# A change to a kernel

A Trainium2 kernel in Tile for eight cores. Each change is traced through the code before it is run; then its result is given, and at the end why.

## The inputs

From the reference program:

~~~python
kernel_name = 'mk_seq_postln_d1_jaxref_r4_19c1e3'
~~~

The reference program's inputs, by name, type and shape, before any split over the cores:

~~~text
L0_attn_x: bfloat16 [4, 1024, 512]
L0_attn_w_qkv: bfloat16 [512, 6144]
L0_attn_w_o: bfloat16 [2048, 512]
L0_ffn_router_w: bfloat16 [32, 512]
L0_ffn_e_bias: bfloat16 [32]
L0_ffn_W_gate: bfloat16 [32, 512, 256]
L0_ffn_W_up: bfloat16 [32, 512, 256]
L0_ffn_W_down: bfloat16 [32, 256, 512]
L0_ffn_shared_gate: bfloat16 [512, 512]
L0_ffn_shared_up: bfloat16 [512, 512]
L0_ffn_shared_down: bfloat16 [512, 512]
~~~

## The kernel

This version passes the check below. Parts that the changes do not touch are left out, as marked.

~~~python
import numpy as np
import ml_dtypes
import concourse.bass as bass
import concourse.tile as tile
from concourse import mybir
_N_CORES = 8
F32 = mybir.dt.float32
BF = mybir.dt.bfloat16
I32 = mybir.dt.int32
U32 = mybir.dt.uint32
ALU = mybir.AluOpType
ACT = mybir.ActivationFunctionType
AX = mybir.AxisListType
GROUPS = [list(range(8))]
ALL8 = ("core_a", "core_b", "hbm")
B, S, D = 4, 1024, 512
NH, DH = 16, 128
E, K, I = 32, 4, 256
CAP = 160
RS_S = 0.703952253
RS_A = 2.38924456
RS_B = 3.0 / RS_S ** 2
RS_C = 0.5 * RS_S ** 3
SCALE_QK = 1.0 / float(np.sqrt(np.float32(DH)))
def input_shard_spec():
    return {
        "L0_ffn_W_gate": (ALL8, None, None),
        "L0_ffn_W_up": (ALL8, None, None),
        "L0_ffn_W_down": (ALL8, None, None),
    }
def _consts():
# ... lines 32 to 44 left out
    c["iota32"] = np.tile(np.arange(32, dtype=np.float32), (128, 1))
# ... lines 46 to 49 left out
    c["iota128"] = np.tile(np.arange(128, dtype=np.float32), (128, 1)).astype(bf)
    c["jrow"] = np.repeat((pj[:, None] == np.arange(4)[None, :]).astype(np.float32), 128, 1).astype(bf)
    c["pidx"] = np.arange(128, dtype=np.float32)[:, None]
    c["cbase"] = np.tile((e // 4 * 128).astype(np.float32), (128, 1))
# ... lines 54 to 70 left out
class _Sched:
    def __init__(self, caps):
        self.caps, self.used = dict(caps), {k: 0 for k in caps}
        self.eng = dict(P=0.0, V=0.0, A=0.0, G=0.0)
        self.now = 0.0
        self.dma = 0.0
        self.slots = [0, 1]
        self.freed = {}
        self.floor = 0.0
        self.slow = 1.0
    def xfer(self, dur):
        self.dma = max(self.dma, self.now + 0.6) + dur
        return self.dma + 0.7
    def get(self, tag, n=1):
        yield lambda: self.used[tag] + n <= self.caps[tag]
        self.used[tag] += n
        times = sorted(self.freed.get(tag, []))
        self.floor = max([self.floor] + times[:n])
        self.freed[tag] = times[n:]
    def get_slot(self):
        yield lambda: bool(self.slots)
        return self.slots.pop()
    def put_slot(self, slot):
        self.slots.append(slot)
    def put(self, tag, n=1):
        self.used[tag] -= n
        self.freed.setdefault(tag, []).extend([self.now] * n)
        assert self.used[tag] >= 0, tag
    def run(self, gens):
        n = len(gens)
        live, end, req = list(range(n)), [self.now] * n, [None] * n
        def step(i, back=None):
            self.now = end[i]
            self.floor = 0.0
            try:
                req[i] = next(gens[i])
            except StopIteration:
                live.remove(i)
            end[i] = max(end[i] if back is None else back, self.floor)
        for i in range(n):
            step(i)
        t = 0.0
        while live:
            best = None
            moved = False
            for i in list(live):
                r = req[i]
                if callable(r):
                    if not r():
                        continue
                    end[i] = max(end[i], t)
                    step(i)
                    moved = True
                    break
                names, dur, gap = r[:3]
                dur *= self.slow if names == "P" else 1.0
                e = min(names, key=lambda k: max(end[i] + gap, self.eng[k]))
                st = max(end[i] + gap, self.eng[e])
                key = max(end[i] + gap, t) if e == "A" else st
                if best is None or key < best[0] - 0.05:
                    best = (key, i, e, dur, st)
            if moved:
                continue
            assert best is not None, f"no step can run: {self.used}"
            key, i, e, dur, st = best
            t = max(t, key)
            back = end[i] if len(req[i]) > 3 else None
            end[i] = self.eng[e] = st + dur
            self.picked = e
            step(i, back)
def _seq(*parts):
    for p in parts:
        if callable(p):
            p = p()
        if p is not None:
            yield from p
def _until(cond):
    while not cond():
        yield cond
def kernel(tc: tile.TileContext, ins: dict, outs: list) -> None:
# ... lines 151 to 160 left out
    x1_dram = nc.dram_tensor("x1_all", [B * S, D], BF)
    y_dram = [nc.dram_tensor(f"y_all{i}", [E * CAP, D], BF) for i in range(3)]
    from contextlib import ExitStack
    with ExitStack() as st:
        cp = st.enter_context(tc.tile_pool(name="const", bufs=1))
        wp = st.enter_context(tc.tile_pool(name="wts", bufs=1))
        big = st.enter_context(tc.tile_pool(name="big", bufs=1))
        sm = st.enter_context(tc.tile_pool(name="small", bufs=2))
        keep = st.enter_context(tc.tile_pool(name="keep", bufs=1))
        psS = st.enter_context(tc.tile_pool(name="psS", bufs=2, space=bass.MemoryType.PSUM))
        psO = st.enter_context(tc.tile_pool(name="psO", bufs=1, space=bass.MemoryType.PSUM))
        psM = st.enter_context(tc.tile_pool(name="psM", bufs=2, space=bass.MemoryType.PSUM))
        def pipeline(slow):
            def cload(name, shape, dt, src=None):
                t = cp.tile(shape, dt, name="c_" + name)
                nc.sync.dma_start(out=t[:], in_=cd[name][:, :] if src is None else src)
                return t
            ident = cload("ident", [128, 128], BF)
            xn0 = big.tile([128, 8, D], BF, name="xn", tag="xn", bufs=2)
# ... lines 180 to 182 left out
            wq_sb = wp.tile([128, 4, 2, 256], BF, name="wq_sb")
# ... lines 184 to 186 left out
            xown = keep.tile([128, B, D], BF, name="xown")
            nc.scalar.dma_start(out=xown[:], in_=x[:, bass.ds(pid_act * 128, 128), :].rearrange("b p d -> p b d"))
            ones1 = cload("ones1", [128, 1], F32)
            wv_sb = big.tile([128, 4, 2048], BF, name="wv_sb", tag="wvx", bufs=1)
# ... lines 191 to 193 left out
            wo_sb = wp.tile([128, 16, D], BF, name="wo_sb")
# ... lines 195 to 197 left out
            rwn = big.tile([32, D], BF, name="rwn", tag="pr", bufs=8)
# ... lines 199 to 201 left out
            ebb = cp.tile([128, 32], BF, name="ebb")
            nc.sync.dma_start(out=ebb[:], in_=eb.rearrange("(o e) -> o e", o=1).broadcast_to([128, 32]))
            mhalf = cp.tile([128, 1], F32, name="mhalf")
# ... lines 205 to 218 left out
            rwT = wp.tile([128, 4, 32], BF, name="rwT")
            def load_router():
                yield from sc.get("pm")
                yield "P", 0.18, 0.0
                ps = psM.tile([128, 4, 32], BF, name="pm")
                for c in range(4):
                    nc.tensor.transpose(ps[:, c, :], rwn[:, c * 128:(c + 1) * 128], ident[:32, :32])
                yield "V", 0.13, 0.2
                nc.vector.tensor_copy(rwT[:], ps[:])
                sc.put("pm")
            def load_T(w, name, dst):
                yield from sc.get("xn")
                n = big.tile([128, 4, 512], BF, name="wnat", tag="xn", bufs=2)
                nc.sync.dma_start(out=n[:], in_=w.rearrange("(c p) d -> p c d", p=128))
                t = wp.tile([128, 4, 512], BF, name=name)
                for dk in range(4):
                    yield from sc.get("pm")
                    yield "P", 0.26, 6.0 if dk == 0 else 0.0
                    p = psM.tile([128, 512], BF, name="pm")
# ... lines 238 to 244 left out
            wd_sb = wp.tile([128, 4, 2, 512], BF, name="wd_sb")
            def load_experts():
                yield from sc.get("wvx")
                wgu = big.tile([128, 2, 4, 4, 256], BF, name="wgu", tag="wvx", bufs=1)
                wg_sb, wu_sb = wgu[:, 0], wgu[:, 1]
                for j in range(4):
                    nc.sync.dma_start(out=wg_sb[:, j], in_=wg[j].rearrange("(c p) i -> p c i", p=128))
                    nc.sync.dma_start(out=wu_sb[:, j], in_=wu[j].rearrange("(c p) i -> p c i", p=128))
                    nc.sync.dma_start(out=wd_sb[:, j], in_=wd[j].rearrange("(c p) d -> p c d", p=128))
                wexp.extend((wg_sb, wu_sb))
            carry = [keep.tile([32, 1], F32, name=f"carry{b}") for b in range(B + 1)]
            nc.vector.memset(carry[0][:], 0.0)
            dtab = keep.tile([128, 128], BF, name="dtab")
            nc.vector.memset(dtab[:], 0.0)
            wts_k, row_k, x1s_k = [], [], []
            xTs = [big.tile([128, 8, 4, 128], BF, name="xT", bufs=2) for b in range(1)]
            def ev():
                return nc.vector.tensor_copy if sc.picked == "V" else nc.scalar.copy
            def transpose_x0():
                xT = xTs[0]
                for n in range(8):
                    yield from sc.get("pm")
                    yield "P", 0.43, 12.0 if n == 0 else 0.0
                    p = psM.tile([128, 512], BF, name="pm")
                    for c in range(4):
                        nc.tensor.transpose(p[:, c * 128:(c + 1) * 128], xn0[:, n, c * 128:(c + 1) * 128], ident[:])
                    yield "VA", 0.33, 0.2
                    ev()(xT[:, n, :, :], p[:].rearrange("p (c t) -> p c t", c=4))
                    sc.put("pm")
            xoT = keep.tile([128, B, 4, 128], BF, name="xoT")
            def transpose_own():
                for b in range(B):
                    yield from sc.get("pm")
                    yield "P", 0.26, 0.0
                    p = psM.tile([128, 512], BF, name="pm")
                    for c in range(4):
                        nc.tensor.transpose(p[:, c * 128:(c + 1) * 128], xown[:, b, c * 128:(c + 1) * 128], ident[:])
                    yield "V", 0.33, 0.2
                    nc.vector.tensor_copy(xoT[:, b, :, :], p[:].rearrange("p (c t) -> p c t", c=4))
                    sc.put("pm")
            def gather_xT(b):
                yield from sc.get("xT")
                yield "G", 0.1, 0.3
                sc.xfer(2.9)
                xT = big.tile([128, 8, 4, 128], BF, name="xT", bufs=2)
                xTs.append(xT)
                with tc.collective(replica_groups=GROUPS, stream="x", shared_outs=[xT[:]], sems=1) as cc:
                    (s,) = cc.sems
                    inc = cc.remote_dma_broadcast_einops(xT[:], xoT[:, b], remote_sem=s, repeat="R p c f -> S p R c f")
                    cc.wait_inc(s, inc, acquire=[xT[:]])
            vT = big.tile([128, B, 2, 8, 128], F32, name="vT", bufs=1)
            def project_v():
                for c16 in range(16):
                    r, h = c16 // 2, c16 % 2
                    yield from sc.get("pm")
                    for c in range(4):
                        if c % 2 == 0:
                            yield "P", 0.53, max(0.0, 29.0 - sc.now) if c16 == 0 else 0.0
                        if c == 0:
                            p = psM.tile([128, 512], F32, name="pm")
                        nc.tensor.matmul(p[:].rearrange("p (b t) -> p b t", b=B), wv_sb[:, c, c16 * 128:(c16 + 1) * 128],
                                         xoT[:, :, c, :], start=(c == 0), stop=(c == 3))
                    yield ("VA", 0.60, 0.2, "on") if c16 < 15 else ("VA", 0.60, 0.2)
                    ev()(vT[:, :, h, r, :], p[:].rearrange("p (b t) -> p b t", b=B))
                    sc.put("pm")
                sc.put("wvx")
                done.add("v")
            qks = {}
            def project(b):
                xT = xTs[b]
                qks[b] = {}
                for h in range(2):
                    for s2 in (1, 0):
                        yield from sc.get("qk")
                        t = qks[b][h, s2] = big.tile([128, S], BF, name="qk", bufs=8)
                        for half in range(2):
                            yield from sc.get("pm")
                            for c in range(4):
                                if c % 2 == 0:
                                    yield "P", 0.53, (2.9 if b and h == 0 and s2 and not half and c == 0 else 0.0)
                                if c == 0:
                                    p = psM.tile([128, 512], F32, name="pm")
                                nc.tensor.matmul(p[:].rearrange("p (r t) -> p r t", r=4),
                                                 wq_sb[:, c, s2, h * 128:(h + 1) * 128],
                                                 xT[:, half * 4:(half + 1) * 4, c, :], start=(c == 0), stop=(c == 3))
                            yield ("VA", 0.60, 0.2, "on") if half == 0 else ("VA", 0.60, 0.2)
                            ev()(t[:, half * 512:(half + 1) * 512], p[:])
                            sc.put("pm")
                    done.add(("qk", b, h))
                sc.put("xT")
            def scores(b, h, qt):
                p = psS.tile([128, S], F32, name="S")
                for half in range(2):
                    nc.tensor.matmul(p[:, half * 512:(half + 1) * 512], qks[b][h, 0][:, qt * 128:(qt + 1) * 128],
                                     qks[b][h, 1][:, half * 512:(half + 1) * 512], start=True, stop=True)
                return p
            accs = []
            bank = psO.tile([128, 512], F32, name="bank")
            def small_ps(slot, p, n):
                o = 128 + 144 * slot
                return bank[:p, o:o + n]
            c4s, rsums = {}, {}
            def attend(b):
                c4 = c4s[b] = big.tile([128, 8, 4], BF, name="c4", bufs=2)
                rs = sm.tile([128, 2, 8], F32, name="rsum")
                rb = sm.tile([128, 2, 8], BF, name="rb")
                prs, cps = {}, {}
                def colsum(h, qt):
                    if qt == 0:
                        cps[h] = bank[:, 64 * h:64 * h + 64].rearrange("p (q k) -> p q k", q=8)
                    for kt in range(8):
                        nc.tensor.matmul(cps[h][:, qt, kt:kt + 1], prs[h, qt][:, kt * 128:(kt + 1) * 128],
                                         rb[:, h, qt:qt + 1], start=True, stop=True)
                    if qt == 7:
                        cs = sm.tile([128, 8], F32, name="cs")
                        nc.vector.reduce_sum(cs[:], cps[h].rearrange("p q k -> p k q"), axis=AX.X)
                        nc.vector.tensor_copy(c4[:, :, h], cs[:])
                        nc.vector.tensor_tensor(c4[:, :, 2 + h], cs[:], c4[:, :, h], op=ALU.subtract)
                def recip(h, qt):
                    with nc.allow_low_precision(reason="the reciprocal row sums are matmul operands"):
                        nc.vector.reciprocal(rb[:, h, qt:qt + 1], rs[:, h, qt:qt + 1])
                steps = [(h, qt) for h in range(2) for qt in range(8)]
                LAG = 3
                for i, (h, qt) in enumerate(steps):
                    if qt == 0:
                        yield from _until(lambda: ("qk", b, h) in done)
                        yield from sc.get("cps") if h == 0 else ()
                    yield "P", 0.70, 0.5
# ... lines 373 to 375 left out
                    pr = prs[h, qt] = big.tile([128, S], BF, name="pr", tag="pr", bufs=8)
                    if slow:
                        m = sm.tile([128, 1], F32, name="slow_m")
                        nc.vector.reduce_max(m[:], p[:], axis=AX.X)
                        nm = sm.tile([128, 1], F32, name="slow_nm")
                        nc.vector.tensor_scalar(nm[:], m[:], -SCALE_QK, None, op0=ALU.mult)
                        nc.scalar.activation(pr[:], p[:], ACT.Exp, bias=nm[:], scale=SCALE_QK, accum_out=rs[:, h, qt:qt + 1])
                    else:
                        nc.scalar.activation(pr[:], p[:], ACT.Exp, scale=SCALE_QK, accum_out=rs[:, h, qt:qt + 1])
                    sc.eng["A"] = max(sc.eng["A"], sc.now) + 1.1
                    if i >= LAG:
                        colsum(*steps[i - LAG])
                    if qt == 7:
                        sc.put("qk", 2)
                for i in range(LAG):
                    yield "P", 0.18, 0.9
# ... lines 392 to 396 left out
            def count_safe(b):
                yield "V", 0.49, 1.5
                rs = rsums[b]
                ok = sm.tile([128, 16], F32, name="ok")
                ok2 = sm.tile([128, 16], F32, name="ok2")
                cnt = sm.tile([128, 1], F32, name="okc")
# ... lines 403 to 406 left out
                acc = keep.tile([128, 4], F32, name=f"okacc{b}")
# ... lines 408 to 412 left out
            def exchange_c(b):
                yield from _until(lambda: b in rsums)
                c4 = c4s[b]
                yield from sc.get("pm")
                yield "P", 0.64, 0.8
                p = psM.tile([4, 8, 128], BF, name="pm")
# ... lines 419 to 421 left out
                cs = sm.tile([4, 8, 128], BF, name="csend", bufs=1)
# ... lines 423 to 426 left out
                crecv = sm.tile([4, 8, 128], BF, name="crecv")
# ... lines 428 to 433 left out
            def exchange_flags():
# ... lines 435 to 438 left out
                fs = sm.tile([4, 8, 8], BF, name="fsend", bufs=1)
# ... lines 440 to 442 left out
                frecv = sm.tile([4, 8, 8], BF, name="frecv", bufs=1)
# ... lines 444 to 448 left out
            def layernorm_stats(t):
                yield "V", 1.00, 0.13
                stt = sm.tile([128, 6], F32, name="bnst", bufs=4)
                nc.vector.bn_stats(stt[:], t)
                mv = sm.tile([128, 2], F32, name="bnmv", bufs=4)
                nc.vector.bn_aggr(mv[:], stt[:])
                ve = sm.tile([128, 1], F32, name="bnve", bufs=4)
                nc.vector.tensor_scalar(ve[:], mv[:, 1:2], 1e-5, None, op0=ALU.add)
                yield "V", 0.27, 0.13
                y = sm.tile([128, 1], F32, name="bny", bufs=4)
                sh = sm.tile([128, 1], I32, name="bnsh", bufs=4)
                nc.vector.tensor_scalar(sh[:], ve[:].bitcast(I32), 1, None, op0=ALU.logical_shift_right)
                nc.vector.tensor_scalar(y[:].bitcast(I32), sh[:], -1.0, float(0x5F1FFFF9), op0=ALU.mult, op1=ALU.add)
                for c in (RS_A, RS_B):
                    yield "V", 0.33, 0.13
                    z = sm.tile([128, 1], F32, name="bnz", bufs=4)
                    nc.vector.scalar_tensor_tensor(z[:], y[:], ve[:], y[:], op0=ALU.mult, op1=ALU.mult)
                    y2 = sm.tile([128, 1], F32, name="bny", bufs=4)
# ... lines 467 to 469 left out
                rs = sm.tile([128, 1], F32, name="bnrs", bufs=4)
                nc.vector.tensor_scalar(rs[:], y[:], RS_C, None, op0=ALU.mult)
                return mv, rs
            def tokens(b):
                yield from _until(lambda: b in crs and "v" in done)
                crecv = crs[b]
                yield from sc.get("pr", 2)
                vc = [big.tile([128, 8, 128], BF, name="vc", tag="pr", bufs=8) for _ in range(2)]
                yield from sc.get("pa")
                pa = psO.tile([128, 512], F32, name="pa")
                for i in range(5):
                    if i < 4:
                        h, half = i // 2, i % 2
                        yield from sc.get("pm")
                        yield "P", 0.37, max(0.0, ct[b] - sc.now) if i == 0 else 0.0
                        p = psM.tile([128, 4, 128], F32, name="pm")
                        nc.tensor.matmul(p[:], hsel[:, h, :], crecv[:, half * 4:(half + 1) * 4, :], start=True, stop=True)
# ... lines 487 to 495 left out
                sc.put("pr", 2)
                yield from _until(lambda: (b == 0 or b - 1 in placed) and (b < 2 or "row" in tks[b - 2]))
                yield "V", 0.60, 0.3
                t = sm.tile([128, D], F32, name="tsum", bufs=1)
# ... lines 500 to 503 left out
                nmr = sm.tile([128, 1], F32, name="x1nmr", bufs=1)
                nc.vector.scalar_tensor_tensor(nmr[:], mv[:, 0:1], -1.0, rs[:], op0=ALU.mult, op1=ALU.mult)
                x1h = sm.tile([128, D], BF, name="x1h")
                nc.scalar.activation(x1h[:], t[:], ACT.Identity, bias=nmr[:], scale=rs[:])
                x1 = keep.tile([128, D], F32, name=f"x1s{b}")
# ... lines 509 to 512 left out
                x1l = sm.tile([128, D], BF, name="x1l", bufs=1)
# ... lines 514 to 516 left out
                p = psM.tile([128, 8, 128], BF, name="pm")
# ... lines 518 to 522 left out
                x1T = keep.tile([128, 4, 128], BF, name=f"x1T{b}")
                nc.vector.tensor_copy(x1T[:], p[:, 0:4, :])
                x1lT = sm.tile([128, 4, 128], BF, name="x1lT", bufs=1)
# ... lines 526 to 533 left out
                ex = sm.tile([128, 32], F32, name="r_ex")
# ... lines 535 to 538 left out
                sc0 = sm.tile([128, 32], F32, name="r_sc0")
                nc.vector.reciprocal(sc0[:], ex[:])
                sx = sm.tile([128, 32], F32, name="r_sc")
                nc.vector.tensor_tensor(sx[:], sc0[:], ebb[:], op=ALU.add)
                v4 = sx[:].rearrange("p (g c) -> p g c", c=4)
                pr6 = sm.tile([128, 8, 6], F32, name="r_p6", bufs=1)
# ... lines 545 to 547 left out
                gs = sm.tile([128, 8], F32, name="r_gs")
                nc.vector.reduce_max(gs[:], pr6[:], axis=AX.X)
                yield "V", 0.95, 0.13
                g8 = sm.tile([128, 8], F32, name="r_g8")
                gi = sm.tile([128, 8], U32, name="r_gi")
                nc.vector.max(g8[:], gs[:])
                nc.vector.max_index(gi[:], g8[:], gs[:])
                g3 = sm.tile([128, 8, 3], F32, name="r_g3", bufs=1)
                nc.vector.tensor_tensor(g3[:], iota32[:, 0:8].unsqueeze(2).broadcast_to([128, 8, 3]),
                                        gi[:, 0:3].unsqueeze(1).broadcast_to([128, 8, 3]), op=ALU.is_equal)
                gm = sm.tile([128, 8], F32, name="r_gm")
                nc.vector.reduce_sum(gm[:], g3[:], axis=AX.X)
                mk = sm.tile([128, 32], F32, name="r_mk")
# ... lines 561 to 563 left out
                m8 = sm.tile([128, 8], F32, name="r_m8")
                mi = sm.tile([128, 8], U32, name="r_mi")
                nc.vector.max(m8[:], mk[:])
                nc.vector.max_index(mi[:], m8[:], mk[:])
                oh = keep.tile([128, 4, 32], BF, name=f"oh{b}")
# ... lines 569 to 576 left out
                cT = sm.tile([32, 128], BF, name="cT")
# ... lines 578 to 584 left out
                ei = keep.tile([128, 4], F32, name=f"ei{b}")
                nc.vector.tensor_copy(ei[:], mi[:, 0:4])
                tk["ei"] = ei
                ow = sm.tile([128, 4, 32], F32, name="r_ow", bufs=1)
                nc.vector.tensor_tensor(ow[:], oh[:], sc0[:].unsqueeze(1).broadcast_to([128, 4, 32]), op=ALU.mult)
                w4 = sm.tile([128, 4], F32, name="r_w4")
                nc.vector.reduce_sum(w4[:], ow[:], axis=AX.X)
                yield "V", 0.73, 0.13
                wsum = sm.tile([128, 1], F32, name="r_ws")
                nc.vector.reduce_sum(wsum[:], w4[:], axis=AX.X)
                nc.vector.tensor_scalar(wsum[:], wsum[:], 1e-20, None, op0=ALU.add)
                wr = sm.tile([128, 1], F32, name="r_wr")
                nc.vector.reciprocal(wr[:], wsum[:])
                wk = keep.tile([128, 4], F32, name=f"wk{b}")
# ... lines 599 to 601 left out
                slot = yield from sc.get_slot()
                yield "P", 0.64, max(0.0, sent + 0.6 - sc.now)
                p = small_ps(slot, 128, 128)
                for r in range(8):
# ... lines 606 to 611 left out
            def shared(b):
                yield from _until(lambda: b in placed and len(shT) == 3)
                tk = tks[b]
                sgT, suT, sdT = shT
                x1T = tk["x1T"]
                yield from sc.get("pr", 1)
                h = big.tile([128, 4, 128], BF, name="sh_h", tag="pr", bufs=8)
                for ik in range(4):
                    yield from sc.get("pm")
                    yield "P", 0.53, 0.0
                    pg = psM.tile([128, 2, 128], F32, name="pm")
                    for c in range(4):
                        nc.tensor.matmul(pg[:, 0, :], sgT[:, c, ik * 128:(ik + 1) * 128], x1T[:, c, :], start=(c == 0), stop=(c == 3))
                    for c in range(4):
                        nc.tensor.matmul(pg[:, 1, :], suT[:, c, ik * 128:(ik + 1) * 128], x1T[:, c, :], start=(c == 0), stop=(c == 3))
                    yield "A", 0.16, 0.2
                    th = sm.tile([128, 128], F32, name="sh_th", bufs=1)
                    nc.scalar.activation(th[:], pg[:, 0, :], ACT.Tanh, scale=0.5)
                    yield "V", 0.53, 0.2
                    tg = sm.tile([128, 128], F32, name="sh_tg", bufs=1)
                    nc.vector.scalar_tensor_tensor(tg[:], th[:], 1.0, pg[:, 0, :], op0=ALU.add, op1=ALU.mult)
                    nc.vector.scalar_tensor_tensor(h[:, ik, :], tg[:], 0.5, pg[:, 1, :], op0=ALU.mult, op1=ALU.mult)
                    sc.put("pm")
                yield from sc.get("pm")
                yield "P", 1.05, 0.2
                pd = psM.tile([128, 512], F32, name="pm")
                for ik in range(4):
                    nc.tensor.matmul(pd[:], h[:, ik, :], sdT[:, ik, :], start=(ik == 0), stop=(ik == 3))
                sc.put("pr", 1)
                yield "V", 0.60, 0.2
                nc.vector.tensor_tensor(tk["x1s"][:], pd[:], tk["x1s"][:], op=ALU.add)
                sc.put("pm")
                done.add(("sh", b))
            def exchange_tok(b, tk):
                call = big.tile([32, 8, 128], BF, name="call", bufs=2)
                with tc.collective(replica_groups=GROUPS, stream="t", shared_outs=[call[:]], sems=1) as cc:
                    (s,) = cc.sems
                    inc = cc.remote_dma_broadcast_einops(call[:], tk["cT"][:], remote_sem=s, repeat="R p f -> S p R f")
                    cc.wait_inc(s, inc, acquire=[call[:]])
                return call
            def exchange_x1(b, tk):
                xv = x1_dram[b * S:(b + 1) * S, :].rearrange("(r p) d -> p r d", p=128)
                with tc.collective(replica_groups=GROUPS, stream="v", shared_outs=[xv], sems=1) as cc:
                    (s,) = cc.sems
                    inc = cc.remote_dma_broadcast_einops(xv, tk["x1h"][:], remote_sem=s, repeat="R p f -> S p R f")
                    cc.wait_inc(s, inc, acquire=[xv])
            def rows(b):
                yield from _until(lambda: b in placed and (b == 0 or "row" in tks[b - 1]))
                tk, call = tks[b], calls[b]
                cnt = call[:, :, 127]
                yield "V", 0.55, 0.13
                tmp = sm.tile([32, 8], F32, name="p_tmp")
                pf = sm.tile([32, 1], F32, name="p_pf")
                tot = sm.tile([32, 1], F32, name="p_tot")
# ... lines 666 to 672 left out
                dg = sm.tile([32, 32], BF, name="p_dg")
                nc.vector.tensor_scalar(dg[:], ident[:32, :32], pf[:], None, op0=ALU.mult)
                compact = b >= 2 and not slow
                if compact:
                    yield "V", 0.27, 0.13
                    st = sm.tile([32, 1], F32, name="p_st", bufs=1)
                    nc.vector.tensor_scalar(st[:], carry[b][:], float(CAP), None, op0=ALU.min)
                    new = sm.tile([32, 1], BF, name="p_new", bufs=1)
# ... lines 681 to 686 left out
                    off = sm.tile([32, 1], F32, name="p_off", bufs=1)
                    nc.vector.tensor_tensor(off[:], pb[:], st[:], op=ALU.subtract)
                    ov = sm.tile([32, 1], F32, name="p_ov", bufs=1)
                    nc.vector.tensor_tensor(ov[:], pb[:], new[:], op=ALU.add)
                    sc.put_slot(slot)
                    ovb = sm.tile([32, 1], BF, name="p_ovb", bufs=1)
                    nc.vector.tensor_scalar(ovb[:], ov[:], 128.5, None, op0=ALU.is_gt)
                    dg2 = sm.tile([32, 32], BF, name="p_dg2", bufs=1)
# ... lines 695 to 697 left out
                    po = small_ps(slot, 1, 1)
                    nc.tensor.matmul(po[:], ovb[:], ones32[:, 0:1], start=True, stop=True)
                    yield "V", 0.06, 0.2
                    tk["over"] = sm.tile([1, 1], F32, name="p_over")
                    nc.vector.tensor_copy(tk["over"][:], po[:])
                    sc.put_slot(slot)
                slot = yield from sc.get_slot()
                yield "P", 0.27, 0.2
                pp = small_ps(slot, 128, 64)
                for k in range(4):
                    nc.tensor.matmul(pp[:, 0:32], upper[:], tk["oh"][:, k, :], start=(k == 0), stop=False)
                nc.tensor.matmul(pp[:, 0:32], ones32[:], dg[:], start=False, stop=True)
                if compact:
                    nc.tensor.matmul(pp[:, 32:64], ones32[:], dg2[:], start=True, stop=True)
                yield "V", 0.53, 0.2
                pm = sm.tile([128, 4, 32], F32, name="p_pm", bufs=1)
                nc.vector.tensor_tensor(pm[:], tk["oh"][:], pp[:, 0:32].unsqueeze(1).broadcast_to([128, 4, 32]), op=ALU.mult)
                p4 = sm.tile([128, 4], F32, name="p_p4")
                nc.vector.reduce_sum(p4[:], pm[:], axis=AX.X)
                yield "V", 1.1 if compact else 0.45, 0.0
                wv = keep.tile([128, 4], F32, name=f"wv{b}")
                nc.vector.scalar_tensor_tensor(wv[:], p4[:], float(CAP), tk["wk"][:], op0=ALU.is_le, op1=ALU.mult)
                rowf = sm.tile([128, 4], F32, name="p_rowf")
                if compact:
                    ob = sm.tile([128, 32], F32, name="p_ob", bufs=1)
                    nc.vector.tensor_tensor(ob[:], pp[:, 32:64], cbase[:], op=ALU.add)
                    nc.vector.tensor_tensor(pm[:], tk["oh"][:], ob[:].unsqueeze(1).broadcast_to([128, 4, 32]), op=ALU.mult)
                    nc.vector.reduce_sum(rowf[:], pm[:], axis=AX.X)
                    nc.vector.tensor_tensor(rowf[:], rowf[:], p4[:], op=ALU.add)
                else:
                    nc.vector.scalar_tensor_tensor(rowf[:], tk["ei"][:], float(CAP), p4[:], op0=ALU.mult, op1=ALU.add)
                sc.put_slot(slot)
                yield "V", 0.47, 0.13
                nc.vector.tensor_scalar(rowf[:], rowf[:], -1.0, float(E * CAP - 1), op0=ALU.add, op1=ALU.min)
                row = keep.tile([128, 4], I32, name=f"row{b}")
                nc.vector.tensor_copy(row[:], rowf[:])
                nc.vector.tensor_scalar(row[:], row[:], 0, E * CAP - 1, op0=ALU.max, op1=ALU.min)
                tk["wv"], tk["row"] = wv, row
            def experts(batches, ydst):
                yield from _until(lambda: batches[-1] in placed and len(wexp) == 2)
                wg_sb, wu_sb = wexp
                lo, hi = 32 * batches[0], 32 * (batches[-1] + 1)
                yield from sc.get("xn", 2)
                yield from sc.get("pr", 1)
                yield from sc.get("pm")
                yield "P", 0.11, 0.2
                pe = psM.tile([128, 1], F32, name="pm")
                nc.tensor.matmul(pe[:hi, :], tri[:hi, :hi], dtab[:hi, 127:128], start=True, stop=True)
                yield "V", 0.49, 0.2
                ex = sm.tile([128, 1], F32, name="e_ex")
                nc.vector.tensor_copy(ex[lo:hi], pe[lo:hi])
                sc.put("pm")
                en = sm.tile([128, 1], F32, name="e_en")
                nc.vector.tensor_tensor(en[lo:hi], ex[lo:hi], dtab[lo:hi, 127:128], op=ALU.add)
                dp = sm.tile([128, 129], BF, name="e_dp")
                nc.vector.tensor_scalar(dp[lo:hi, 0:128], dtab[lo:hi, :], ex[lo:hi], 200.0, op0=ALU.add, op1=ALU.min)
                nc.vector.tensor_copy(dp[lo:hi, 128:129], basec[lo:hi])
                yield "V", 0.30, 0.13
                ge = big.tile([128, 640], BF, name="e_ge", tag="pr", bufs=8)
                nc.vector.tensor_scalar(ge[lo:hi], stab[lo:hi], ex[lo:hi], None, op0=ALU.is_ge)
                yield "V", 0.80, 0.13
                ohs = big.tile([128, 640], BF, name="e_oh", tag="pr", bufs=8)
                nc.vector.scalar_tensor_tensor(ohs[lo:hi], stab[lo:hi], en[lo:hi], ge[lo:hi], op0=ALU.is_lt, op1=ALU.mult)
                idx = sm.tile([128, 5], I32, name="e_idx")
                xg = big.tile([128, 5, D], BF, name="xg", tag="xn", bufs=2)
                for i in range(5):
                    yield from sc.get("pm")
                    yield "P", 0.18, 0.2 if i == 0 else 0.0
                    pg = psM.tile([128, 132], F32, name="pm")
                    nc.tensor.matmul(pg[:, 0:129], ohs[lo:hi, i * 128:(i + 1) * 128], dp[lo:hi, :], start=True, stop=True)
                    yield "V", 0.45, 0.2
                    le = sm.tile([128, 128], F32, name="e_le", bufs=1)
                    ct = sm.tile([128, 1], F32, name="e_ct")
                    nc.vector.tensor_scalar(le[:], pg[:, 0:128], sval[:, i:i + 1], None, op0=ALU.is_le, op1=ALU.add, accum_out=ct[:])
                    nc.vector.tensor_tensor(idx[:, i:i + 1], ct[:], pg[:, 128:129], op=ALU.add)
                    sc.put("pm")
                yield "V", 0.07, 0.13
                sc.put("pr", 1)
                nc.vector.tensor_scalar(idx[:], idx[:], 0, B * S - 1, op0=ALU.max, op1=ALU.min)
                yield "G", 0.7, max(0.2, x1t[batches[-1]] - sc.now)
                gt = [sc.xfer(0.8) + 1.2 for i in range(5)]
                for i in range(5):
                    nc.gpsimd.indirect_dma_start(out=xg[:, i, :], out_offset=None, in_=x1_dram[:, :],
                                                 in_offset=bass.IndirectOffsetOnAxis(ap=idx[:, i:i + 1], axis=0))
                xgT = big.tile([128, 4, 640], BF, name="xgT", tag="xn", bufs=2)
                for i in range(5):
                    yield from sc.get("pm")
                    yield "P", 0.26, max(0.0, gt[i] - sc.now)
                    pt = psM.tile([128, 512], BF, name="pm")
                    for c in range(4):
                        nc.tensor.transpose(pt[:, c * 128:(c + 1) * 128], xg[:, i, c * 128:(c + 1) * 128], ident[:])
                    yield "VA", 0.33, 0.2
                    ev()(xgT[:, :, i * 128:(i + 1) * 128], pt[:].rearrange("p (c t) -> p c t", c=4))
                    sc.put("pm")
                for j in range(4):
                    yield from sc.get("S")
                    yield from sc.get("pr", 1)
                    yield "P", 0.76, 0.2 if j == 0 else 0.0
                    sl = slice(j * CAP, (j + 1) * CAP)
                    p = psS.tile([128, 2, 512], F32, name="S")
                    pG = p[:, 0, 0:2 * CAP].rearrange("p (i s) -> p i s", i=2)
                    pU = p[:, 1, 0:2 * CAP].rearrange("p (i s) -> p i s", i=2)
                    for u, (w, pp) in enumerate(((wg_sb, pG), (wu_sb, pU))):
                        for it in range(2):
                            for c in range(4):
                                nc.tensor.matmul(pp[:, it, :], w[:, j, c, it * 128:(it + 1) * 128], xgT[:, c, sl], start=(c == 0), stop=(c == 3))
                        if u == 0:
                            yield "P", 0.66, 0.0
                    sc.eng["A"] = max(sc.eng["A"], sc.now) + 0.4
                    th = big.tile([128, 2, CAP], F32, name="e_th", tag="pr", bufs=8)
                    nc.scalar.activation(th[:], pG, ACT.Tanh, scale=0.5)
                    yield "V", 0.93, 0.5
                    tg = big.tile([128, 2, CAP], F32, name="e_tg", tag="pr", bufs=8)
                    nc.vector.scalar_tensor_tensor(tg[:], th[:], 1.0, pG, op0=ALU.add, op1=ALU.mult)
                    hh = big.tile([128, 2, CAP], BF, name="e_h", tag="pr", bufs=8)
                    nc.vector.scalar_tensor_tensor(hh[:], tg[:], 0.5, pU, op0=ALU.mult, op1=ALU.mult)
                    sc.put("S")
                    yield from sc.get("qk")
                    ysb = big.tile([80, 2, D], BF, name="ysb", tag="qk", bufs=8)
                    for c in range(2):
                        yield from sc.get("pm")
                        yield "P", 0.53, 0.2
                        py = psM.tile([80, D], F32, name="pm")
                        for it in range(2):
                            nc.tensor.matmul(py[:], hh[:, it, c * 80:(c + 1) * 80], wd_sb[:, j, it, :], start=(it == 0), stop=(it == 1))
                        yield ("VA", 0.55, 0.2, "on") if c == 0 else ("VA", 0.55, 0.2)
                        sc.put("pm")
                        ev()(ysb[:, c, :], py[:])
                    sc.put("pr", 1)
                    yield "G", 0.05, 0.3
                    sc.put("qk")
                    arr = sc.xfer(3.6)
                    yv = ydst[:, :].rearrange("(r j c p) d -> j p r c d", r=8, j=4, p=80)[j]
                    with tc.collective(replica_groups=GROUPS, stream="y", shared_outs=[yv], sems=1) as cc:
                        (s,) = cc.sems
                        inc = cc.remote_dma_broadcast_einops(yv, ysb[:], remote_sem=s, repeat="R p c f -> S p R c f")
                        cc.wait_inc(s, inc, acquire=[yv])
                sc.put("xn", 2)
                ready[id(ydst)] = arr
            def experts_last(b, ydst):
                yield from _until(lambda: b in placed and len(wexp) == 2)
                wg_sb, wu_sb = wexp
                lo, hi = 32 * b, 32 * b + 32
                yield from sc.get("pm")
                yield "P", 0.06, 0.2
                pe = psM.tile([128, 1], F32, name="pm")
                nc.tensor.matmul(pe[:hi, :], tri[:hi, :hi], dtab[:hi, 127:128], start=True, stop=True)
                yield "V", 0.33, 0.2
                en = sm.tile([128, 1], F32, name="e_en")
                nc.vector.tensor_tensor(en[lo:hi], pe[lo:hi], dtab[lo:hi, 127:128], op=ALU.add)
                ex = sm.tile([128, 1], F32, name="e_ex")
                nc.vector.tensor_scalar(ex[lo:hi], pe[lo:hi], float(CAP), None, op0=ALU.min)
                ln = sm.tile([128, 1], BF, name="e_ln", bufs=1)
                nc.vector.scalar_tensor_tensor(ln[lo:hi], en[lo:hi], float(CAP), ex[lo:hi], op0=ALU.min, op1=ALU.subtract)
                sc.put("pm")
                yield from sc.get("pm")
                yield "P", 0.06, 0.2
                pc = psM.tile([128, 1], F32, name="pm")
                nc.tensor.matmul(pc[:], slt[lo:hi, :], ln[lo:hi, :], start=True, stop=True)
                yield "V", 0.75, 0.2
                cs = sm.tile([128, 1], F32, name="e_cs", bufs=1)
                nc.vector.tensor_copy(cs[lo:hi], pc[lo:hi])
                ce = sm.tile([128, 1], F32, name="e_ce", bufs=1)
                nc.vector.tensor_tensor(ce[lo:hi], pc[lo:hi], ln[lo:hi], op=ALU.add)
                ge = sm.tile([128, 128], BF, name="e_ge1", bufs=1)
                nc.vector.tensor_scalar(ge[lo:hi], iota128[lo:hi], cs[lo:hi], None, op0=ALU.is_ge)
                oh = sm.tile([128, 128], BF, name="e_oh1", bufs=1)
                nc.vector.scalar_tensor_tensor(oh[lo:hi], iota128[lo:hi], ce[lo:hi], ge[lo:hi], op0=ALU.is_lt, op1=ALU.mult)
                sc.put("pm")
                yield "V", 0.23, 0.13
                dp = sm.tile([128, 129], BF, name="e_dp")
                nc.vector.tensor_scalar(dp[lo:hi, 0:128], dtab[lo:hi, :], cs[lo:hi], 255.0, op0=ALU.add, op1=ALU.min)
                nc.vector.tensor_copy(dp[lo:hi, 128:129], basec[lo:hi])
                yield from sc.get("pm")
                yield "P", 0.22, 0.2
                pg = psM.tile([128, 132], F32, name="pm")
                nc.tensor.matmul(pg[:, 0:129], oh[lo:hi, :], dp[lo:hi, :], start=True, stop=True)
                yield "V", 0.65, 0.2
                le = sm.tile([128, 128], F32, name="e_le", bufs=1)
                ct = sm.tile([128, 1], F32, name="e_ct")
                nc.vector.tensor_scalar(le[:], pg[:, 0:128], pidx[:], None, op0=ALU.is_le, op1=ALU.add, accum_out=ct[:])
                idx = sm.tile([128, 1], I32, name="e_idx1", bufs=1)
                nc.vector.tensor_tensor(idx[:], ct[:], pg[:, 128:129], op=ALU.add)
                nc.vector.tensor_scalar(idx[:], idx[:], 0, B * S - 1, op0=ALU.max, op1=ALU.min)
                sc.put("pm")
                yield from sc.get("pr", 4)
                yield "G", 0.15, max(0.2, x1t[b] - sc.now)
                gt = sc.xfer(0.4) + 1.2
                xg = big.tile([128, D], BF, name="xg1", tag="pr", bufs=8)
                nc.gpsimd.indirect_dma_start(out=xg[:], out_offset=None, in_=x1_dram[:, :],
                                             in_offset=bass.IndirectOffsetOnAxis(ap=idx[:, 0:1], axis=0))
                yield from sc.get("pm")
                yield "P", 0.43, 0.0
                pk = psM.tile([128, 4, 128], F32, name="pm")
                for j in range(4):
                    nc.tensor.matmul(pk[:, j, :], jrow[lo:hi, j, :], oh[lo:hi, :], start=True, stop=True)
                yield "A", 0.48, 0.2
                sc.put("pm")
                mask = sm.tile([128, 4, 128], BF, name="e_mask", bufs=1)
                nc.scalar.copy(mask[:], pk[:])
                yield from sc.get("pm")
                yield "P", 0.9, max(0.0, gt - sc.now)
                pt = psM.tile([128, 512], BF, name="pm")
                for c in range(4):
                    nc.tensor.transpose(pt[:, c * 128:(c + 1) * 128], xg[:, c * 128:(c + 1) * 128], ident[:])
                yield "V", 0.33, 0.2
                sc.put("pm")
                xgT = big.tile([128, 4, 128], BF, name="xgT1", tag="pr", bufs=8)
                nc.vector.tensor_copy(xgT[:], pt[:].rearrange("p (c t) -> p c t", c=4))
                yield from sc.get("pa")
                py = psO.tile([128, D], F32, name="pa")
                hs, gu = [], {}
                yield from _until(lambda: "att" in done)
                def up(j):
                    yield from sc.get("S")
                    yield "P", 1.06, 0.2 if j == 0 else 0.0
                    p = gu[j] = psS.tile([128, 2, 4, 128], F32, name="S")
                    for u in range(2):
                        w = (wg_sb, wu_sb)[u]
                        for it in range(2):
                            for c in range(4):
                                nc.tensor.matmul(p[:, u, it, :], w[:, j, c, it * 128:(it + 1) * 128], xgT[:, c, :], start=(c == 0), stop=(c == 3))
                    th = gu[j, "th"] = big.tile([128, 2, 128], F32, name="e_th", tag="pr", bufs=8)
                    nc.scalar.activation(th[:], p[:, 0, 0:2, :], ACT.Tanh, scale=0.5)
                    sc.eng["A"] = max(sc.eng["A"], sc.now) + 0.4
                yield from up(0)
                for j in range(4):
                    if j < 3:
                        yield from up(j + 1)
                    yield "V", 1.26, 0.5 if j == 3 else 0.0
                    p = gu[j]
                    tg = big.tile([128, 2, 128], F32, name="e_tg", tag="pr", bufs=8)
                    nc.vector.scalar_tensor_tensor(tg[:], gu[j, "th"][:], 1.0, p[:, 0, 0:2, :], op0=ALU.add, op1=ALU.mult)
                    nc.vector.scalar_tensor_tensor(tg[:], tg[:], 0.5, p[:, 1, 0:2, :], op0=ALU.mult, op1=ALU.mult)
                    hh = big.tile([128, 2, 128], BF, name="e_h", tag="pr", bufs=8)
                    nc.vector.tensor_tensor(hh[:], tg[:], mask[:, j, :].unsqueeze(1).broadcast_to([128, 2, 128]), op=ALU.mult)
                    sc.put("S")
                    yield "P", 0.53, 0.2
                    for it in range(2):
                        nc.tensor.matmul(py[:], hh[:, it, :], wd_sb[:, j, it, :], start=(j == 0 and it == 0), stop=(j == 3 and it == 1))
                sc.put("pr", 4)
                yield "V", 0.60, 0.2
                ysb = sm.tile([128, D], BF, name="ysb1", bufs=1)
                nc.vector.tensor_copy(ysb[:], py[:])
                sc.put("pa")
                yield "G", 0.05, 0.2
                yv = ydst[0:1024, :].rearrange("(r p) d -> p r d", r=8)
                with tc.collective(replica_groups=GROUPS, stream="y", shared_outs=[yv], sems=1) as cc:
                    (s,) = cc.sems
                    inc = cc.remote_dma_broadcast_einops(yv, ysb[:], remote_sem=s, repeat="R p f -> S p R f")
                    cc.wait_inc(s, inc, acquire=[yv])
                ready[id(ydst)] = sc.xfer(2.9)
            def finish(b, ysrc):
                yield from _until(lambda: id(ysrc) in ready and b in tks and "row" in tks[b] and ("qk", 3, 1) in done)
                tk = tks[b]
                yield from sc.get("qk", 4)
                yield from sc.get("pr", 1)
                yield "G", 0.5, max(0.0, ready[id(ysrc)] - sc.now)
                gt = sc.xfer(3.2) + 1.4
                ygs = []
                dw = big.tile([128, 4, 128], BF, name="dw", tag="pr", bufs=8)
                for k in range(4):
                    yg = big.tile([128, D], BF, name="yg", tag="qk", bufs=8)
                    nc.gpsimd.indirect_dma_start(out=yg[:], out_offset=None, in_=ysrc[:, :],
                                                 in_offset=bass.IndirectOffsetOnAxis(ap=tk["row"][:, k:k + 1], axis=0))
                    ygs.append(yg)
                for k in range(4):
                    yield "A", 0.29, 0.0
                    nc.scalar.activation(dw[:, k], ident[:], ACT.Copy, scale=tk["wv"][:, k:k + 1])
                yield from _until(lambda: ("sh", b) in done)
                yield from sc.get("pm")
                yield "P", 0.9, max(0.0, gt - sc.now)
                pa = psM.tile([128, D], F32, name="pm")
                for k in range(4):
                    nc.tensor.matmul(pa[:], dw[:, k], ygs[k][:], start=(k == 0), stop=(k == 3))
                sc.put("qk", 4)
                sc.put("pr", 1)
                yield from sc.get("pr", 2)
                yield "V", 0.60, 0.2
                t2 = big.tile([128, D], F32, name="tsum2", tag="pr", bufs=8)
                nc.vector.tensor_tensor(t2[:], pa[:], tk["x1s"][:], op=ALU.add)
                sc.put("pm")
                mv, rs = yield from layernorm_stats(t2[:])
                yield "V", 0.07, 0.13
                nmr = sm.tile([128, 1], F32, name="ynmr", bufs=2)
                nc.vector.scalar_tensor_tensor(nmr[:], mv[:, 0:1], -1.0, rs[:], op0=ALU.mult, op1=ALU.mult)
                yield "A", 0.71, 0.2
                y = big.tile([128, D], BF, name="yfin", tag="pr", bufs=8)
                nc.scalar.activation(y[:], t2[:], ACT.Identity, bias=nmr[:], scale=rs[:])
                sc.put("pr", 2)
                yield from sc.get("xT")
                yield "G", 0.05, 0.2
                every = big.tile([128, 8, D], BF, name="every", tag="xT", bufs=2)
                with tc.collective(replica_groups=GROUPS, stream="o", shared_outs=[every[:]], sems=1) as cc:
                    (s,) = cc.sems
                    inc = cc.remote_dma_broadcast_einops(every[:], y[:], remote_sem=s, repeat="R p f -> S p R f")
                    cc.wait_inc(s, inc, acquire=[every[:]])
                nc.sync.dma_start(out=out[b].rearrange("(r p) d -> p r d", p=128), in_=every[:])
                sc.xfer(2.9)
                sc.xfer(3.2)
                sc.put("xT")
            tks, crs, calls, shT, wexp, flags, ct, x1t = {}, {}, {}, [], [], [], {}, {}
            placed, ready, done = set(), {}, set()
            sc = _Sched(dict(pm=2, S=1, pr=4, qk=8, xn=2, xT=2, pa=1, cps=1, wvx=1))
            sc.used.update(xn=1, xT=1, wvx=1)
            eng = {mybir.EngineType.PE, mybir.EngineType.Activation, mybir.EngineType.DVE, mybir.EngineType.Pool}
            def new_slots(b, ydst):
                return experts([b], ydst) if slow else experts_last(b, ydst)
            def free(tag):
                sc.put(tag)
            def attend_all():
                for b in range(B):
                    yield from attend(b)
                sc.caps["pr"] = 8
                sc.slow = 1.0
                sc.caps["S"] = 2
                done.add("att")
            def chain(b):
                return _seq(exchange_c(b), tokens(b))
            def full_experts():
                return _seq(_until(lambda: 0 in rsums), load_T(sg, "sgT", shT), load_T(su, "suT", shT), load_T(sd, "sdT", shT), experts([0, 1], y_dram[0]))
            def safe():
                for b in range(B):
                    yield from _until(lambda: b in rsums)
                    yield from count_safe(b)
                yield from _until(lambda: 3 in placed)
                yield from exchange_flags()
            with tc.manual_schedule(engines=eng):
                ys = [y_dram[0], y_dram[0], y_dram[1], y_dram[2]]
                sc.run([
                    chain(0), chain(1), chain(2), chain(3), new_slots(3, y_dram[2]), rows(0), rows(1), full_experts(), attend_all(),
                    rows(3), finish(3, ys[3]),
                    _seq(transpose_x0(), lambda: free("xn"), project(0), transpose_own(), gather_xT(1), gather_xT(2), load_router(),
                         lambda: project(1), gather_xT(3), project_v(), load_experts(), lambda: project(2), lambda: project(3)),
                    new_slots(2, y_dram[1]), rows(2),
                    _seq(*[shared(b) for b in range(B)]), finish(0, ys[0]), finish(1, ys[1]), finish(2, ys[2]), safe(),
                ])
                frecv = flags[0]
                fl = sm.tile([1, 1], F32, name="fl")
                nc.vector.reduce_sum(fl[:], frecv[0:1, :, 0], axis=AX.X)
                for b in range(2, B):
                    if "over" in tks[b]:
                        nc.vector.tensor_tensor(fl[:], fl[:], tks[b]["over"][:], op=ALU.add)
                flag = sm.tile([1, 1], I32, name="flag")
                nc.vector.tensor_copy(flag[:], fl[:])
            return flag
        flag = pipeline(False)
        unsafe = nc.values_load(flag[0:1, 0:1], min_val=0, max_val=128)
        with tc.If(unsafe > 0):
            pipeline(True)
~~~

## The check

Each version is built for the chip and then run in the instruction-level simulator with its race detector on. The run must end, and the outputs must be finite and agree with the reference within bounds. A version can fail by a data race, a semaphore race, a deadlock, NaN or inf, wrong values, a read of memory that it has not written, or a refusal by the build. The simulator fills memory that was never written with NaN and refuses most reads of bytes that still belong to an earlier tile. Tile gives a tile its slot at its first write; tiles of one tag take their slots in the order in which the code first writes them, while other ready work may be reordered; a deadlock over slots is found when the kernel is built.

## Change 1, to the kernel above

~~~diff
--- before.py
+++ after.py
@@ -896,7 +896,7 @@
                 mask = sm.tile([128, 4, 128], BF, name="e_mask", bufs=1)
                 nc.scalar.copy(mask[:], pk[:])
                 yield from sc.get("pm")
-                yield "P", 0.9, max(0.0, gt - sc.now)
+                yield "P", 0.43, max(0.0, gt - sc.now)
                 pt = psM.tile([128, 512], BF, name="pm")
                 for c in range(4):
                     nc.tensor.transpose(pt[:, c * 128:(c + 1) * 128], xg[:, c * 128:(c + 1) * 128], ident[:])
@@ -1027,8 +1027,9 @@
                 sc.run([
                     chain(0), chain(1), chain(2), chain(3), new_slots(3, y_dram[2]), rows(0), rows(1), full_experts(), attend_all(),
                     rows(3), finish(3, ys[3]),
+                    _seq(_until(lambda: ("qk", 1, 1) in done), project_v(), load_experts()),
                     _seq(transpose_x0(), lambda: free("xn"), project(0), transpose_own(), gather_xT(1), gather_xT(2), load_router(),
-                         lambda: project(1), gather_xT(3), project_v(), load_experts(), lambda: project(2), lambda: project(3)),
+                         lambda: project(1), gather_xT(3), lambda: project(2), lambda: project(3)),
                     new_slots(2, y_dram[1]), rows(2),
                     _seq(*[shared(b) for b in range(B)]), finish(0, ys[0]), finish(1, ys[1]), finish(2, ys[2]), safe(),
                 ])
~~~

### Trace

1. The diff.
 - Hunk 1: in `experts_last`, the duration yielded before four transposes into `pt` (tag `pm`) goes from 0.9 to 0.43. Only a number of `_Sched` changes.
 - Hunk 2: a new generator `_seq(_until(("qk",1,1) in done), project_v(), load_experts())` joins `sc.run`, ahead of the projection sequence.
 - Hunk 3: those two calls leave the projection sequence, so `project(2)` follows `gather_xT(3)`. Touched: `pm`, `wvx`, `qk`, `xT`, `vT`, `xoT`, `wv_sb`, `wgu`, `wd_sb`.

2. Hunk 1. The value is added to `eng["P"]` and `end[i]`. The transposes still read `xg` after the indirect DMA, a dependency that Tile derives from the tiles. Issue order may move; no operand does.

3. Does the new generator start legally? Its first request is a callable, so `run` evaluates `r()` and skips it while false. `done` is bound before `sc.run`. `done.add(("qk", b, h))` with b=1, h=1 comes at the end of `project(1)`, so the condition does become true.

4. Who writes `xoT` before `project_v` reads it? In the remaining sequence, `transpose_own()` runs for b=0..3 before `gather_xT(1)`, `gather_xT(2)`, `load_router` and `project(1)`. All four `xoT[:, b]` copies are therefore emitted before the flag. `wv_sb` is loaded before the run. `vT` is read by `tokens`, which waits for `"v" in done`, set after c16=15.

5. Can `pm` lock up? Cap 2, two buffers. For c16=0, `project_v` takes one unit, yields P at c=0 and c=2, evacuates, and puts. `project(2)` now overlaps it and does the same. Neither asks for a second tag while holding `pm`, so a holder always finishes. Each p is `[128,512]` F32, 2048 bytes, one bank; overlapping accumulation groups lie in separate banks, so one group's `start` clears nothing of the other's, as the Trainium skill on PSUM describes for the 2 KiB zero region.

6. `wvx`: used starts at 1, cap 1. `project_v` puts after its last evacuation; `load_experts` then gets and writes `wgu`. Their mutual order is unchanged, and the slot release depends on the `wv_sb` matmuls. Experts wait on `len(wexp) == 2`.

7. `xT`: starts 1; `project(0)` puts to 0; gathers 1 and 2 bring 2; `project(1)` puts to 1; gather 3 brings 2; `project(2)` and `project(3)` bring 0. Same as before. `qk`: projects 0 and 1 take 8; project 2 waits for attend's puts of 2 per head. `finish` waits for `("qk", 3, 1)`, so it cannot take units from an unfinished projection.

8. Could later `"v"` jam tokens? If chains 0 and 1 both wait on it, the run loop takes chain 0 first: `pr` 2, `pa` 1. Chain 1 takes `pr` to 4 and waits for `pa`. Chain 0 then needs `pm` and engines, and puts its `pr`. `tokens(1)` waits for 0 in `placed`, reached without `pr` or `pa` on the printed lines. `experts_last(2)` may hold `pa` and 4 `pr` until `"att"`, but attend requests neither.

9. The loosest place is `crecv`, two buffers: a third `exchange_c(2)` needs `tokens(0)` to have read the first. Formerly `project_v` preceded `project(2)` in one generator, so this was forced. Is it still so? `project_v` carries 32 P steps of 0.53, about 17 µs, and stands before the projection sequence; `best` is replaced only when smaller by 0.05, so ties go to it. `exchange_c(2)` needs all of attend(2): its own 16 steps at about 1.1 of A, after attend(1)'s 16, plus 32 P steps of `project(2)`. That leaves over 30 µs for `project_v` and the first read. `tokens` also precedes it in the list. The order holds by modelled time rather than by a wait; the remaining `crecv` lines are left out.

10. Collectives: gather 3 stays after project 1, and all cores emit one program, so Pool order is common. `pipeline(True)` uses the same lists; there `new_slots` calls `experts`, which takes `xn`, untouched by the move. SP is not in `eng`; the `wgu` DMAs wait for the `wvx` slot.

11. Weighing: nothing reads unwritten bytes, and no cycle among counters appears. The riskiest new access is `project_v` reading `xoT` from a separate generator, closed by the `("qk", 1, 1)` condition after `transpose_own()`. A remaining doubt is the `crecv` turnover under a shifted schedule. The forecast is a pass.

Verdict before the run: it passes the check (chance of passing: 83 in 100).

### Result

The version passed the check.

## Why change 1 passed

A near version read memory that it had not written, or went out of bounds:

~~~text
concourse.bass_interp.WorkerFailure: Worker process crashed during simulation: 1 (exit code 1), 2 (exit code 1), 3 (exit code 1), 4 (exit code 1), 5 (exit code 1), 6 (exit code 1), 7 (exit code 1), 8 (exit code 1)
Worker 1 raised RuntimeError: Attempt to read data for sbuf tensor xoT_191 (id: 41) accessed memory that's uninitialized
(The other workers' errors are in this exception's `raised`, and on stderr.)
~~~

From that version to this one:

~~~diff
--- before.py
+++ after.py
@@ -1028,7 +1028,7 @@
                     chain(0), chain(1), chain(2), chain(3), new_slots(3, y_dram[2]), rows(0), rows(1), full_experts(), attend_all(),
                     rows(3), finish(3, ys[3]),
+                    _seq(_until(lambda: ("qk", 1, 1) in done), project_v(), load_experts()),
                     _seq(transpose_x0(), lambda: free("xn"), project(0), transpose_own(), gather_xT(1), gather_xT(2), load_router(),
                          lambda: project(1), gather_xT(3), lambda: project(2), lambda: project(3)),
-                    _seq(_until(lambda: ("qk", 0, 1) in done), project_v(), load_experts()),
                     new_slots(2, y_dram[1]), rows(2),
                     _seq(*[shared(b) for b in range(B)]), finish(0, ys[0]), finish(1, ys[1]), finish(2, ys[2]), safe(),
~~~

The easiest break is `project_v` reading all four batches of `xoT` (`xoT[:, :, c, :]`) from a generator separate from its writer. `_Sched` picks steps from all generators by counters, conditions and modelled start times, so a read emitted before `transpose_own()` has no earlier writer to depend on.

The line that holds is `_until(lambda: ("qk", 1, 1) in done)`. That mark is set at the end of `project(1)`, which follows `transpose_own()` in its `_seq`, so all four `nc.vector.tensor_copy(xoT[:, b, :, :], ...)` are emitted first.

In the near version the condition was `("qk", 0, 1) in done`. `project(0)` sets it, and `transpose_own()` comes after `project(0)`. The generator also stood after the projection sequence in the list, but a place in the list makes no generator wait for `transpose_own()`. `project_v` could therefore be picked before some or all of the copies, and the run stopped with "xoT_191 ... uninitialized". The message does not name the reader. By the printed lines it is the `project_v` matmul: the two versions differ only in when `project_v()` and `load_experts()` may start, and the other printed reader, `gather_xT`, still follows `transpose_own()`. The rule comes from the code and the message: the dependency that Tile derives for a read on its writer exists only if that write is already emitted. In the kernel before the change, one `_seq` placed `project_v()` after `transpose_own()`.

On a chip. No chip run of this version is shown, and a pass in the simulator leaves that open.

The trace in hindsight. The forecast was right. Step 4 decided it, and step 11 named the same access and line. Step 1 counts three hunks; the printed diff has two, and the second holds both the added and the removed calls.

Step 9 is false three times. "32 P steps of `project(2)`": there are 2·2·2 groups with 2 yields each, 16 steps, 8.48 µs. "so this was forced": the old `_seq` put only the mark "v" before `project(2)`; the `crecv` read sits in `tokens(0)`, another generator. "over 30 µs" counts all 16 steps of `attend(1)`; its first head needs only `("qk", 1, 0)`, so 8 + 16 steps are sure, 26.4 µs at 1.1. That does not settle the margin either: `project_v` asks 16.96 of P, and those 24 steps ask 24 · 0.70 = 16.8 of P as well.

The `crecv` slots, `placed` and the `wv_sb` load rested partly on left-out lines; the pass settles the `crecv` doubt for this schedule in the simulator.

To carry over. When a generator is moved out of a sequence and gated by a done mark, check that the mark is set after every writer of what it reads, not merely near its old position.
